# Start-up and tail scheduling of the fused LoRA FFN kernel: tensor-engine warm-up matmuls, earlier A-factor loads and split, earlier normalise, last store shared by two queues

A Trainium2 kernel in raw Bass, reviewed for correctness before it was run.

## The reference

~~~python
import numpy as np
import jax
import jax.numpy as jnp
def _softmax(x, axis=-1):
    return jax.nn.softmax(x, axis=axis)
def _gelu(x):
    return jax.nn.gelu(x, approximate=True)
def _silu(x):
    return jax.nn.silu(x)
def _sigmoid(x):
    return jax.nn.sigmoid(x)
def _layernorm(x, axis=-1, eps=1e-05):
    m = jnp.mean(x, axis=axis, keepdims=True)
    v = jnp.var(x, axis=axis, keepdims=True)
    return (x - m) / jnp.sqrt(v + eps)
def _scatter_add(tgt, idx, src, axis=0):
    return tgt.at[idx].add(src)
def _segment_sum(src, seg, n):
    return jax.ops.segment_sum(src, seg, n)
kernel_name = 'mk_adaln_ffn_d1_seqx_r8_79b45e'
def setup_inputs(seed: int=0):
    np.random.seed(seed)
    _w = jnp.asarray
    def _rec_inputs():
        import jax
        import jax.numpy as jnp
        _rk = jax.random.key(seed)
        x = 7.22e-05 + 1 * jax.random.normal(jax.random.fold_in(_rk, 1), (128, 32, 512), jnp.float32)
        _lenS = 32 - jax.random.randint(jax.random.fold_in(_rk, 7), (128,), 0, max(1, 32 // 4) + 1, jnp.int32)
        _lenS2 = 32 - jax.random.randint(jax.random.fold_in(_rk, 8), (128,), 0, max(1, 32 // 4) + 1, jnp.int32)
        itok_B_2_6 = jax.random.randint(jax.random.fold_in(_rk, 11), (128,), 2, 7, jnp.int32)
        return (x, itok_B_2_6)
    x, itok_B_2_6 = _rec_inputs()
    def _L0_cond_setup():
        import jax, jax.numpy as jnp
        import numpy as np
        B, N, H, F = (4, 64, 512, 1376)
        L, R, RANK = (1, 16, 16)
        SCALE = 0.5
        key = jax.random.key(seed)
        ks = jax.random.split(key, 12)
        nrm = lambda k, shape, fan: jax.random.normal(k, shape, jnp.float32) * fan ** (-0.5)
        inp = {'x': jax.random.normal(ks[0], (B, N, H), jnp.float32), 'W_gate': nrm(ks[1], (F, H), H), 'W_up': nrm(ks[2], (F, H), H), 'W_down': nrm(ks[3], (H, F), F), 'A_gate': nrm(ks[4], (L, R, RANK, H), H), 'B_gate': nrm(ks[5], (L, R, F, RANK), RANK), 'A_up': nrm(ks[6], (L, R, RANK, H), H), 'B_up': nrm(ks[7], (L, R, F, RANK), RANK), 'A_down': nrm(ks[8], (L, R, RANK, F), F), 'B_down': nrm(ks[9], (L, R, H, RANK), RANK), 'lora_indices': jax.random.randint(ks[10], (B,), 0, R), 'layer_idx': 0}
        return inp
    _L0_cond_all = _L0_cond_setup()
    _L0_cond_in = {k: v for k, v in _L0_cond_all.items() if k in ('W_gate', 'W_up', 'W_down', 'A_gate', 'B_gate', 'A_up', 'B_up', 'A_down', 'B_down')}
    del _L0_cond_all
    def _L0_ffn_setup():
        import jax, jax.numpy as jnp
        import numpy as np
        QUANT_LEVELS = jnp.array([-1.5, -0.5, 0.5, 1.5], dtype=jnp.float32)
        EPS = 1e-05
        key = jax.random.key(seed)
        k1, k2, k3 = jax.random.split(key, 3)
        B, S, D_IN, D_OUT = (4, 256, 512, 512)
        x = jax.random.normal(k1, (B, S, D_IN), dtype=jnp.float32)
        weight_2bit = jax.random.randint(k2, (D_OUT, D_IN), 0, 4, dtype=jnp.int32)
        weight_scale = jnp.ones((1,), dtype=jnp.float32)
        bias = jax.random.normal(k3, (D_OUT,), dtype=jnp.float32)
        return {'x': x, 'weight_2bit': weight_2bit, 'weight_scale': weight_scale, 'bias': bias}
    _L0_ffn_all = _L0_ffn_setup()
    _L0_ffn_in = {k: v for k, v in _L0_ffn_all.items() if k in ('weight_2bit', 'weight_scale', 'bias')}
    del _L0_ffn_all
    return {'x': x, 'itok_B_2_6': itok_B_2_6, 'L0_cond_W_gate': _L0_cond_in['W_gate'], 'L0_cond_W_up': _L0_cond_in['W_up'], 'L0_cond_W_down': _L0_cond_in['W_down'], 'L0_cond_A_gate': _L0_cond_in['A_gate'], 'L0_cond_B_gate': _L0_cond_in['B_gate'], 'L0_cond_A_up': _L0_cond_in['A_up'], 'L0_cond_B_up': _L0_cond_in['B_up'], 'L0_cond_A_down': _L0_cond_in['A_down'], 'L0_cond_B_down': _L0_cond_in['B_down'], 'L0_ffn_weight_2bit': _L0_ffn_in['weight_2bit'], 'L0_ffn_weight_scale': _L0_ffn_in['weight_scale'], 'L0_ffn_bias': _L0_ffn_in['bias']}
def reference(x, itok_B_2_6, L0_cond_W_gate, L0_cond_W_up, L0_cond_W_down, L0_cond_A_gate, L0_cond_B_gate, L0_cond_A_up, L0_cond_B_up, L0_cond_A_down, L0_cond_B_down, L0_ffn_weight_2bit, L0_ffn_weight_scale, L0_ffn_bias):
    import jax
    import jax.numpy as jnp
    def _L0_cond_ref(x, W_gate, W_up, W_down, A_gate, B_gate, A_up, B_up, A_down, B_down, lora_indices, layer_idx):
        import jax, jax.numpy as jnp
        import numpy as np
        B, N, H, F = (4, 64, 512, 1376)
        L, R, RANK = (1, 16, 16)
        SCALE = 0.5
        def lora_add(base, inp, A, B):
            Ab = A[layer_idx][lora_indices]
            Bb = B[layer_idx][lora_indices]
            t = jnp.einsum('bri,bni->bnr', Ab, inp)
            return base + jnp.einsum('bor,bnr->bno', Bb, t) * SCALE
        gate = lora_add(jnp.einsum('bnh,fh->bnf', x, W_gate), x, A_gate, B_gate)
        up = lora_add(jnp.einsum('bnh,fh->bnf', x, W_up), x, A_up, B_up)
        act = jax.nn.silu(gate) * up
        down = lora_add(jnp.einsum('bnf,hf->bnh', act, W_down), act, A_down, B_down)
        return down
    def _L0_ffn_ref(x, weight_2bit, weight_scale, bias):
        import jax, jax.numpy as jnp
        import numpy as np
        QUANT_LEVELS = jnp.array([-1.5, -0.5, 0.5, 1.5], dtype=jnp.float32)
        EPS = 1e-05
        x_abs_max = jnp.clip(jnp.max(jnp.abs(x), axis=-1, keepdims=True), EPS)
        x_norm = x / x_abs_max
        weight_float = QUANT_LEVELS[weight_2bit]
        out = jnp.einsum('bsd,od->bso', x_norm, weight_float)
        out = out * (x_abs_max * weight_scale)
        out = out + bias
        return out
    x = x + _L0_ffn_ref(_L0_cond_ref(x, L0_cond_W_gate, L0_cond_W_up, L0_cond_W_down, L0_cond_A_gate, L0_cond_B_gate, L0_cond_A_up, L0_cond_B_up, L0_cond_A_down, L0_cond_B_down, itok_B_2_6, 0), L0_ffn_weight_2bit, L0_ffn_weight_scale, L0_ffn_bias)
    return x
_drawn_inputs = setup_inputs
def setup_inputs(seed=0):
    import zlib
    import numpy as np
    out = dict(_drawn_inputs(seed))
    spreads = {}
    factors = {}
    for name, (base, spread) in spreads.items():
        noise = np.random.default_rng([zlib.crc32(name.encode()), seed]).standard_normal(out[name].shape)
        drawn = base * np.exp(spread * noise) if base else spread * noise
        out[name] = jnp.asarray(drawn.astype(out[name].dtype))
    for name, factor in factors.items():
        out[name] = (out[name] * factor).astype(out[name].dtype)
    return out
~~~

## The kernel before

This version passed the check below.

Parts that the change does not touch are left out, as marked.

~~~python
from contextlib import ExitStack
import numpy as np
import concourse.bass as bass
from concourse import mybir
F32 = mybir.dt.float32
F32R = mybir.dt.float32r
I32 = mybir.dt.int32
ALU = mybir.AluOpType
ACT = mybir.ActivationFunctionType
AX_X = mybir.AxisListType.X
P = 128
TOKENS = 4096
SEQ = 32
TILE = 256
TILES = TOKENS // TILE
BATCH = TOKENS // SEQ
ENTRIES = TILE // SEQ
SUBS = TILE // P
H = 512
KC = H // P
FF = 1376
FC = -(-FF // P)
FIRST_WIDTH = FF - (FC - 1) * P
WIDTHS = [FIRST_WIDTH] + (FC - 1) * [P]
STARTS = [sum(WIDTHS[:f]) for f in range(FC + 1)]
RANK = 16
LORAS = 16
SCALE = 0.5
PAIR = 2 * RANK
STACK = 3 * PAIR
EPS = 1e-5
AGU = 2 * KC * RANK
FIRST = 6
ROW = 2 * FF + H
PIECES = [(0, FIRST), (FIRST, FC)]
def piece_columns(piece):
    a, b = PIECES[piece]
    return 2 * STARTS[a], 2 * STARTS[b]
PLAN_COLUMNS_STEP = 8
PLAN_ORDER_STEP = 9
WQ_FROM = FC - KC
def wd_turn(f):
    return f + max(0, f - WQ_FROM)
def wq_turn(k):
    return WQ_FROM + 2 * k + 1
def build(nc, x_tok, x_feat, lora_index, places, pair_masks, w_gu, w_down, w_2bit, a_gu, a_down, b_rows, scale_col, bias_rows,
          block_mask_in, identity_in, out):
    with ExitStack() as ctx:
        def sb(name, shape, dt=F32):
            return ctx.enter_context(nc.sbuf_tensor(name, shape, dt))
        def ps(name, shape):
            return ctx.enter_context(nc.psum_tensor(name, shape, F32))
        def sem(name):
            return ctx.enter_context(nc.semaphore(name))
# ... lines 55 to 57 left out
        wq = sb("wq", [P, KC, H], F32R)
        x_raw = sb("x_raw", [P, ENTRIES, KC * SEQ])
        xs = sb("xs", [P, 2, KC, TILE], F32R)
        a_raw = sb("a_raw", [P, ENTRIES, AGU])
# ... lines 62 to 180 left out
        ffn_done = sem("ffn_done")
        def scratch(at, n):
            return b_raw[:, at:at + n]
        idx_places = scratch(0, BATCH + 1).bitcast(I32)
# ... lines 185 to 196 left out
        def chunk_gu(f):
            return STARTS[f] * 2 * KC, 2 * KC * WIDTHS[f]
        def a_raw_chunk(k, n):
            return a_raw[:, 0:n, k * 2 * RANK:(k + 1) * 2 * RANK].rearrange("p e (g r) -> p g e r", g=2)
        def a_split_chunk(part, k, n):
            if n == 2:
                return wgu_first[:, part, k, :, FIRST_WIDTH:P].rearrange("p g (e r) -> p g e r", e=n)
            return a_split[:, part, k, 0:2 * n * RANK].rearrange("p (g e r) -> p g e r", g=2, e=n)
        def ad_split_chunk(part, slot, n):
            return ad_split[:, slot, part * n * RANK:(part + 1) * n * RANK]
        def loras(pair):
            return 2 if pair else ENTRIES
        def b_piece_dmas(pair):
            return 4 if pair else ENTRIES
        x_by_chunk = x_raw[:, :, :].rearrange("p e (k t) -> p k e t", k=KC)
        def xs_split(part):
            return xs[:, part, :, :].rearrange("p k (e t) -> p k e t", e=ENTRIES)
        def plan_at(first_row, tile, e):
            half, at = divmod(e, ENTRIES // 2)
            row = first_row + 32 * half
            return plan[row:row + 1, bass.ds(tile * (ENTRIES // 2) + at, 1)]
        def entry_at(eng, tile, e):
            return eng.value_load(plan_at(0, tile, e), min_val=0, max_val=BATCH - 1)
        def lora_at(eng, tile, e):
            return eng.value_load(plan_at(64, tile, e), min_val=0, max_val=LORAS - 1)
        def load_x_entry(eng, tile, e):
            eng.dma_start(x_raw[:, e, :], x_feat[bass.ds(entry_at(eng, tile, e), 1), :, :]
                          .rearrange("a p n -> (a p) n")).then_inc(x_in, 16)
        def load_a(eng, idx, e, done):
            eng.dma_start(a_raw[:, e, :], a_gu[bass.ds(idx, 1), :, :].rearrange("a p n -> (a p) n")).then_inc(done, 16)
        def a_loads(tile, pair):
            return 16 * loras(pair) * (tile if pair else tile + 1)
        def load_wgu(eng, f):
            at, n = chunk_gu(f)
            if f >= 2:
                eng.wait_ge(wgu_lo, f - 1)
            eng.dma_start(stage_gu[:, f % 2, 0:n], w_gu[:, at:at + n]).then_inc(wgu_in[f % 2], 16)
        def load_wd(eng, f):
            n = wd_turn(f)
            if f >= 2:
                eng.wait_ge(wd_lo, f - 1 if f <= WQ_FROM else f)
            eng.dma_start(stage_d[0:WIDTHS[f], n % 2, :], w_down[STARTS[f]:STARTS[f + 1], :]
                          ).then_inc(wd_in[n % 2], 16)
        def pair_flag(eng):
            eng.wait_ge(plan_ready, 1)
            return eng.value_load(plan_flag, min_val=0, max_val=1)
        def wgu_chunk(part, f):
            if f == 0:
                return wgu_first[:, part, :, :, 0:FIRST_WIDTH]
            at, n = chunk_gu(f)
            at -= chunk_gu(1)[0]
            return wgu[:, part, at:at + n].rearrange("p (k g w) -> p k g w", k=KC, g=2)
        def stage_gu_chunk(f):
            return stage_gu[:, f % 2, 0:chunk_gu(f)[1]].rearrange("p (k g w) -> p k g w", k=KC, g=2)
        block = ctx.enter_context(nc.Block())
        @block.sync
        def _(sp):
            def load_x(tile, first_entry=0, end=ENTRIES):
                sp.wait_ge(x_lo, tile)
                for e in range(first_entry, end):
                    load_x_entry(sp, tile, e)
            def tile_loras(tile, pair):
                return [lora_at(sp, tile, e) for e in ((0, ENTRIES - 1) if pair else range(ENTRIES))]
            def gather_a(idx):
                for e in range(len(idx)):
                    load_a(sp, idx[e], e, a_in)
            def gather_rows(dst, idx, a, b, done):
                for copy in range(2 if len(idx) == 2 else 1):
# ... lines 265 to 281 left out
            def load_mask_gu(tile):
                if not (isinstance(tile, int) and tile == 0):
                    sp.wait_ge(t_masked, tile)
                sp.dma_start(mask_gu, pair_masks[bass.ds(first_run(tile), 1), :, :].rearrange("a p n -> (a p) n")
                             ).then_inc(mask_gu_in, 16)
            def load_mask_d(tile):
                if not (isinstance(tile, int) and tile == 0):
                    sp.wait_ge(td_masked, tile)
                sp.dma_start(mask_d, pair_masks[bass.ds(first_run(tile), 1), :, :]
                             .rearrange("a p n -> (a p) n")).then_inc(mask_d_in, 16)
            def rows_used(tile, piece):
                sp.wait_ge(b_lo, FC * (tile - 1) + PIECES[piece][1])
                sp.wait_ge(ad_ready, FC * (tile - 1) + PIECES[piece][1])
            def load_residual(tile):
                for e in range(ENTRIES):
                    s, at = e * SEQ // P, e * SEQ % P
                    sp.dma_start(x_res[at:at + SEQ, s, :], x_tok[bass.ds(entry_at(sp, tile, e), 1), :, :]
                                 .rearrange("a t n -> (a t) n")).then_inc(xres_in, 16)
            def load_wq(k):
                n = wq_turn(k)
                if k == 0:
                    sp.wait_ge(wd_lo, WQ_FROM)
                else:
                    sp.wait_ge(wq_ready, k)
                sp.dma_start(stage_d[:, n % 2, :].bitcast(I32), w_2bit[:, k, :]).then_inc(wd_in[n % 2], 16)
            def store(tile):
                for s in range(SUBS):
                    sp.wait_ge(out_ready, SUBS * tile + s + 1)
                    for at in range(0, P, SEQ):
                        entry = entry_at(sp, tile, (s * P + at) // SEQ)
                        sp.dma_start(out[bass.ds(entry, 1), :, :].rearrange("a t n -> (a t) n"),
                                     out_rows[at:at + SEQ, s, :]).then_inc(stored, 16)
            def whole_program(pair):
                idx = tile_loras(0, pair)
                if not pair:
                    sp.wait_ge(first_a_in, 32)
                    gather_a(idx)
                if pair:
                    load_mask_gu(0)
                else:
                    sp.dma_start(bd_raw[:, 0:TILE], block_mask_in).then_inc(mask_in, 16)
                    sp.dma_start(bd_raw[:, TILE:TILE + P], identity_in).then_inc(mask_in, 16)
                gather_b(idx, 0)
                gather_ad(idx, 0)
                if pair:
                    sp.dma_start(pair_identity, identity_in).then_inc(const_in, 16)
                sp.dma_start(wscale[:, :], scale_col).then_inc(const_in, 16)
# ... lines 329 to 369 left out
                sp.wait_ge(bd_ready, 1)
                gather_bd(idx)
                sp.wait_ge(wq_ready, KC)
                load_residual(0)
                with sp.Fori(2, TILES) as tile:
                    idx = tile_loras(tile, pair)
                    load_x(tile)
                    sp.wait_ge(a_ready, tile)
                    gather_a(idx)
                    if pair:
                        load_mask_gu(tile)
                        load_mask_d(tile - 1)
                    rows_used(tile, 0)
                    gather_b(idx, 0)
                    gather_ad(idx, 0)
                    store(tile - 2)
                    rows_used(tile, 1)
                    gather_b(idx, 1)
                    gather_ad(idx, 1)
                    sp.wait_ge(bd_ready, tile)
                    gather_bd(idx)
                    sp.wait_ge(stored, 16 * ENTRIES * (tile - 1))
                    load_residual(tile - 1)
                if pair:
                    load_mask_d(TILES - 1)
                store(TILES - 2)
                sp.wait_ge(stored, 16 * ENTRIES * (TILES - 1))
                load_residual(TILES - 1)
                store(TILES - 1)
                sp.wait_ge(stored, 16 * ENTRIES * TILES)
            sp.dma_start(idx_places, lora_index).then_inc(index_in, 16)
            sp.dma_start(number_places, places).then_inc(index_in, 16)
            sp.wait_ge(plan_steps, PLAN_ORDER_STEP)
            for e in range(0, ENTRIES, 2):
                load_x_entry(sp, 0, e)
            load_a(sp, lora_at(sp, 0, 0), 0, first_a_in)
            flag = pair_flag(sp)
            with sp.If(flag == 1):
                whole_program(True)
            with sp.Else():
                whole_program(False)
        @block.gpsimd
        def _(pool):
            def split_a(tile, pair):
                n = loras(pair)
                pool.wait_ge(t_done, tile)
                pool.wait_ge(a_in, a_loads(tile, pair))
                for k in range(KC):
                    pool.tensor_tensor(a_split_chunk(0, k, n), a_raw_chunk(k, n),
                                       ones[:, :, None, None].to_broadcast([P, 2, n, RANK]), ALU.mult
                                       ).then_inc(a_hi, 1)
                for k in range(KC):
                    pool.wait_ge(a_hi, KC * tile + k + 1)
                    last = pool.tensor_tensor(a_split_chunk(1, k, n), a_raw_chunk(k, n),
                                              a_split_chunk(0, k, n).bitcast(F32), ALU.subtract)
                last.then_inc(a_ready, 1)
            def split_bd(tile, pair):
# ... lines 427 to 435 left out
                pool.tensor_tensor(lo, bd_raw[0:rows_in, :], bd_split[0:rows_in, 0, :].bitcast(F32),
                                   ALU.subtract).then_inc(bd_ready, 1)
                if pair:
                    pool.wait_ge(bd_ready, tile + 1)
            def add_residual(tile):
                pool.wait_ge(xres_in, 16 * ENTRIES * (tile + 1))
                for s in range(SUBS):
                    pool.wait_ge(ffn_biased, SUBS * tile + s + 1)
                    pool.tensor_tensor(out_rows[:, s, :], x_res[:, s, :], out_rows[:, s, :], ALU.add
                                       ).then_inc(out_ready, 1)
            def place_mask_and_identity():
                pool.wait_ge(mask_in, 32)
                for columns, at in ((mask_columns, 0), (identity_columns, TILE)):
                    n = columns.shape[1]
                    pool.tensor_tensor(columns, bd_raw[:, at:at + n * SEQ].rearrange("p (e t) -> p e t", t=SEQ),
                                       ones[:, :, None].to_broadcast([P, n, SEQ]), ALU.mult).then_inc(mask_ready, 1)
            def whole_program(pair):
                if not pair:
# ... lines 454 to 471 left out
        def _(act):
            def split_hi_wgu(f):
                act.wait_ge(wgu_in[f % 2], 16 * (f // 2 + 1))
                nc.scalar.activation(wgu_chunk(0, f), stage_gu_chunk(f), ACT.Copy).then_inc(wgu_hi, 1)
            def split_hi_wd(f):
                w, n = WIDTHS[f], wd_turn(f)
                act.wait_ge(wd_in[n % 2], 16 * (n // 2 + 1))
                nc.scalar.activation(wd[0:w, 0, f, :], stage_d[0:w, n % 2, :], ACT.Copy).then_inc(wd_hi, 1)
            def split_hi_b(tile, f, pair):
                w = WIDTHS[f]
# ... lines 482 to 491 left out
            def drain_down(tile, s):
                act.wait_ge(blocks_done, SUBS * tile + s + 1)
                nc.scalar.activation(norm[:, s, :], ps_down[:, s, :], ACT.Copy).then_inc(drained, 1)
            def normalise(tile, s, source):
                act.wait_ge(rinv_ready, SUBS * tile + s + 1)
                nc.scalar.activation(norm[:, s, :], source[:, s, :], ACT.Copy, scale=rinv[:, s:s + 1]
                                     ).then_inc(norm_ready, 1)
            def split_hi_transposed(tile, s, ps_block):
# ... lines 500 to 502 left out
                nc.scalar.activation(dt_split[:, 0, :, :], ps_block.rearrange("p (k t) -> p k t", k=KC),
                                     ACT.Copy).then_inc(dt_hi, 1)
            def split_hi_t(tile, pair):
                act.wait_ge(t_masked, tile + 1)
                if not pair:
                    nc.scalar.activation(t_split[:, 0, :, :], t_psum, ACT.Copy).then_inc(t_hi, 1)
                    return
                for first_row, done in ((0, t_hi), (2 * PAIR, t_hi_again)):
# ... lines 511 to 518 left out
            def copy_first_up(tile, first):
                if not first:
                    act.wait_ge(act_done, FC * (tile - 1) + 1)
                nc.scalar.activation(up_full, ps_up[0:FIRST_WIDTH, 0, 0:TILE], ACT.Copy).then_inc(up_copied, 1)
            def copy_down_lora(tile):
                act.wait_ge(td_done, FC * (tile + 1))
                nc.scalar.activation(td_lo_part, ps_td[PAIR:2 * PAIR, 0:TILE], ACT.Copy).then_inc(td_copied, 1)
            def split_hi_down_lora(tile):
                act.wait_ge(td_masked, tile + 1)
# ... lines 528 to 538 left out
                    act.wait_ge(act_lo, FC * tile + f - 1)
                elif not first:
                    act.wait_ge(act_lo, FC * tile - f)
                nc.scalar.activation(act_full[0:w, f % 2, :], ps_gate[0:w, f % 2, 0:TILE], ACT.Silu
                                     ).then_inc(silu_done, 1)
            def split_hi_act(tile, f, first):
                w = WIDTHS[f]
                act.wait_ge(act_done, FC * tile + f + 1)
                if f >= 2:
                    act.wait_ge(down_done, FC * tile + f - 1)
                elif not first:
                    act.wait_ge(down_done, FC * tile - f)
                nc.scalar.activation(act_split[0:w, 0, f % 2, :], act_full[0:w, f % 2, :], ACT.Copy
                                     ).then_inc(act_hi, 1)
            def run_tile(tile, first, pair):
                act.wait_ge(x_in, 16 * ENTRIES * (tile + 1))
                if not first:
                    act.wait_ge(up_done, FC * tile)
                nc.scalar.activation(xs_split(0), x_by_chunk, ACT.Copy).then_inc(x_hi, 1)
                if first:
                    load_wgu(act, 2)
                    load_wd(act, 0)
                    load_wd(act, 1)
                    if pair:
                        act.wait_ge(first_a_in, 32)
                    else:
                        act.wait_ge(a_in, a_loads(0, pair))
                    for k in range(KC):
                        nc.scalar.activation(a_split_chunk(0, k, loras(pair)), a_raw_chunk(k, loras(pair)),
                                             ACT.Copy).then_inc(a_hi, 1)
                    split_hi_wgu(2)
                    split_hi_wd(0)
                    split_hi_wd(1)
                else:
                    split_hi_act(tile - 1, FC - 1, False)
                split_hi_b(tile, 0, pair)
                split_hi_b(tile, 1, pair)
                if pair:
                    copy_first_gate(tile, first)
                if pair and not first:
                    copy_down_lora(tile - 1)
                split_hi_t(tile, pair)
                if pair and not first:
                    split_hi_down_lora(tile - 1)
                if pair:
                    copy_first_up(tile, first)
                for f in range(FC):
                    if first and 0 < f < FC - 1:
                        split_hi_wd(f + 1)
                    if first and 0 < f < FC - 2:
                        split_hi_wgu(f + 2)
                    silu_gate(tile, f, first, pair)
                    if not first and f == 2:
                        split_hi_transposed(tile - 1, 0, ps_misc[:, :])
                    if f < FC - 2:
                        split_hi_b(tile, f + 2, pair)
                    if not first and f == 0:
                        for s in range(SUBS):
                            drain_down(tile - 1, s)
                    if f < FC - 1:
                        split_hi_act(tile, f, first)
                    if not first and f in (1, 2):
                        normalise(tile - 1, f - 1, norm)
                    if not first and f == 3:
                        split_hi_transposed(tile - 1, 1, ps_misc[:, :])
            act.wait_ge(ones_ready, 1)
            nc.scalar.activation(rinv[:, 0:1], ones[:, :], ACT.Silu).then_inc(table_ready, 1)
            for f in range(2):
                load_wgu(act, f)
            split_hi_wgu(0)
            split_hi_wgu(1)
            act.wait_ge(plan_steps, PLAN_ORDER_STEP)
            for e in range(1, ENTRIES, 2):
                load_x_entry(act, 0, e)
            load_a(act, lora_at(act, 0, ENTRIES - 1), 1, first_a_in)
            def whole_program(pair):
                run_tile(0, True, pair)
                with act.Fori(1, TILES) as tile:
                    run_tile(tile, False, pair)
                split_hi_act(TILES - 1, FC - 1, False)
                if pair:
                    copy_down_lora(TILES - 1)
                    split_hi_down_lora(TILES - 1)
                for s in range(SUBS):
                    normalise(TILES - 1, s, ps_down)
                for s in range(SUBS):
                    split_hi_transposed(TILES - 1, s, ps_last[s])
            flag = pair_flag(act)
            with act.If(flag == 1):
                whole_program(True)
            with act.Else():
                whole_program(False)
        @block.vector
        def _(dve):
            def split_lo_wgu(f):
                dve.wait_ge(wgu_hi, f + 1)
                nc.vector.tensor_tensor(wgu_chunk(1, f), stage_gu_chunk(f), wgu_chunk(0, f).bitcast(F32),
                                        ALU.subtract).then_inc(wgu_lo, 1)
            def split_lo_wd(f):
                w, n = WIDTHS[f], wd_turn(f)
                dve.wait_ge(wd_hi, f + 1)
                nc.vector.tensor_tensor(wd[0:w, 1, f, :], stage_d[0:w, n % 2, :], wd[0:w, 0, f, :].bitcast(F32),
                                        ALU.subtract).then_inc(wd_lo, 1)
            def convert_wq(k):
                n = wq_turn(k)
# ... lines 644 to 646 left out
            def split_lo_b(tile, f, pair):
                w = WIDTHS[f]
                at = 2 * STARTS[f]
                n = PAIR if pair else P
                lo = b_split[2 * PAIR:STACK, 0, f % 2, :, 0:w] if pair else b_split[:, 1, f % 2, :, 0:w]
# ... lines 652 to 655 left out
            def split_ad(tile, f, pair):
# ... lines 657 to 665 left out
                dve.wait_ge(ad_hi, FC * tile + f + 1)
                nc.vector.tensor_tensor(lo, raw, hi.bitcast(F32), ALU.subtract).then_inc(ad_ready, 1)
            def block_scales(tile, s, source):
                done = 2 * (SUBS * tile + s)
# ... lines 670 to 673 left out
                nc.vector.tensor_reduce(amax[:, s:s + 1], source[:, s, :], AX_X, ALU.max,
                                        apply_absolute_value=True).then_inc(amax_steps, 1)
                dve.wait_ge(amax_steps, done + 1)
                nc.vector.tensor_scalar(amax[:, s:s + 1], amax[:, s:s + 1], EPS, None, ALU.max
# ... lines 678 to 682 left out
            def split_lo_transposed(tile, s, ps_block):
                dve.wait_ge(dt_hi, SUBS * tile + s + 1)
                nc.vector.tensor_tensor(dt_split[:, 1, :, :], ps_block.rearrange("p (k t) -> p k t", k=KC),
                                        dt_split[:, 0, :, :].bitcast(F32), ALU.subtract).then_inc(dt_lo, 1)
            def mask_t(tile, pair):
                dve.wait_ge(t_done, tile + 1)
# ... lines 689 to 699 left out
            def split_lo_t(tile, pair):
                dve.wait_ge(t_hi, tile + 1)
                if pair:
                    nc.vector.tensor_tensor(t_split[PAIR:2 * PAIR, 0, :, :], t_full,
                                            t_split[0:PAIR, 0, :, :].bitcast(F32), ALU.subtract).then_inc(t_lo, 1)
                else:
                    nc.vector.tensor_tensor(t_split[:, 1, :, :], t_psum, t_split[:, 0, :, :].bitcast(F32),
                                            ALU.subtract).then_inc(t_lo, 1)
            def mask_down_lora(tile, pair):
                if pair:
# ... lines 710 to 719 left out
            def split_lo_down_lora(tile, pair):
                if pair:
                    dve.wait_ge(td_hi, tile + 1)
                    nc.vector.tensor_tensor(td_split[PAIR:2 * PAIR, 0, :], td_full,
                                            td_split[0:PAIR, 0, :].bitcast(F32), ALU.subtract).then_inc(td_ready, 1)
                else:
                    dve.wait_ge(td_masked, tile + 1)
                    nc.vector.tensor_copy(td_split[:, 0, :], td_psum).then_inc(td_hi, 1)
                    dve.wait_ge(td_hi, tile + 1)
                    nc.vector.tensor_tensor(td_split[:, 1, :], td_psum, td_split[:, 0, :].bitcast(F32),
                                            ALU.subtract).then_inc(td_ready, 1)
            def scale_and_bias(tile, s, ps_block):
                dve.wait_ge(xres_in, 16 * ENTRIES * (tile + 1))
                dve.wait_ge(ffn_scaled, SUBS * (tile + 1))
                dve.wait_ge(ffn_done, SUBS * tile + s + 1)
                nc.vector.scalar_tensor_tensor(out_rows[:, s, :], ps_block, ascale[:, s:s + 1], bias[:, :],
                                               ALU.mult, ALU.add).then_inc(ffn_biased, 1)
            def add_first_lora(tile):
# ... lines 738 to 743 left out
                dve.wait_ge(silu_done, FC * tile + 1)
                dve.wait_ge(up_summed, tile + 1)
                nc.vector.tensor_tensor(gate_full, up_full, gate_full, ALU.mult).then_inc(act_done, 1)
            def gate_times_up(tile, f):
                w = WIDTHS[f]
                dve.wait_ge(silu_done, FC * tile + f + 1)
                dve.wait_ge(up_done, FC * tile + f + 1)
                nc.vector.tensor_tensor(act_full[0:w, f % 2, :], ps_up[0:w, f % 2, 0:TILE],
                                        act_full[0:w, f % 2, :], ALU.mult).then_inc(act_done, 1)
            def split_lo_act(tile, f):
                w = WIDTHS[f]
                dve.wait_ge(act_hi, FC * tile + f + 1)
                nc.vector.tensor_tensor(act_split[0:w, 1, f % 2, :], act_full[0:w, f % 2, :],
                                        act_split[0:w, 0, f % 2, :].bitcast(F32), ALU.subtract).then_inc(act_lo, 1)
            def run_tile(tile, first, pair):
                dve.wait_ge(x_hi, tile + 1)
                nc.vector.tensor_tensor(xs_split(1), x_by_chunk, xs_split(0).bitcast(F32), ALU.subtract
                                        ).then_inc(x_lo, 1)
                if first:
                    for k in range(KC):
                        dve.wait_ge(a_hi, k + 1)
                        last = nc.vector.tensor_tensor(a_split_chunk(1, k, loras(pair)),
                                                       a_raw_chunk(k, loras(pair)),
                                                       a_split_chunk(0, k, loras(pair)).bitcast(F32), ALU.subtract)
                    last.then_inc(a_ready, 1)
                    split_lo_wgu(2)
                    split_lo_wd(0)
                    split_lo_wd(1)
                    if not pair:
                        dve.wait_ge(mask_ready, 2)
                else:
                    split_lo_act(tile - 1, FC - 1)
                split_lo_b(tile, 0, pair)
                split_lo_b(tile, 1, pair)
                mask_t(tile, pair)
                if not first:
                    mask_down_lora(tile - 1, pair)
                split_lo_t(tile, pair)
                if not first:
                    split_lo_down_lora(tile - 1, pair)
                split_ad(tile, 0, pair)
# ... lines 785 to 845 left out
            def whole_program(pair):
# ... lines 847 to 858 left out
                nc.vector.tensor_tensor(out_rows[:, 0, :], x_res[:, 0, :], out_rows[:, 0, :], ALU.add
                                        ).then_inc(out_ready, 1)
                scale_and_bias(TILES - 1, 1, ps_last[1])
                dve.wait_ge(ffn_biased, SUBS * TILES)
                nc.vector.tensor_tensor(out_rows[:, 1, :], x_res[:, 1, :], out_rows[:, 1, :], ALU.add
                                        ).then_inc(out_ready, 1)
            make_plan()
            split_lo_wgu(0)
# ... lines 867 to 873 left out
        def _(pe):
            HI, LO = 0, 1
            PASSES = [(HI, HI), (LO, HI), (HI, LO)]
# ... lines 877 to 895 left out
            def first_chunk_main(tile, first, pair):
                if not first:
                    pe.wait_ge(act_done, FC * tile)
                else:
                    pe.wait_ge(wgu_hi, 1)
                    pe.wait_ge(wgu_lo, 1)
                pe.wait_ge(x_hi, tile + 1)
                if pair:
                    pe.wait_ge(a_ready, tile + 1)
                order = [(HI, HI), (LO, HI), (HI, LO)]
                for n, (ws, xp) in enumerate(order):
                    if xp == LO:
                        pe.wait_ge(x_lo, tile + 1)
                    main_pass(ps_gate, 0, 0, ws, xp, n == 0, pair, pair and n == 2)
                    last = main_pass(ps_up, 0, 1, ws, xp, n == 0, pair, pair and n == 2)
# ... lines 911 to 976 left out
            def lora_b_down(tile, pair):
# ... lines 978 to 981 left out
                for s in range(SUBS):
                    if pair:
                        last = nc.tensor.matmul(ps_down[:, s, :], td_split[0:STACK, 0, s * P:(s + 1) * P],
                                                bd_split[0:STACK, 0, :], start=False, stop=True)
                    else:
                        for n, (tp, bp) in enumerate(PASSES):
                            last = nc.tensor.matmul(ps_down[:, s, :], td_split[:, tp, s * P:(s + 1) * P],
                                                    bd_split[:, bp, :], start=False, stop=(n == 2))
                    last.then_inc(blocks_done, 1)
            def transpose_block(tile, s, ps_block, pair):
                pe.wait_ge(norm_ready, SUBS * tile + s + 1)
                for k in range(KC):
                    last = nc.tensor.transpose(ps_block[:, k * P:(k + 1) * P], norm[:, s, k * P:(k + 1) * P],
                                               pair_identity if pair else general_identity)
                last.then_inc(transposed, 1)
            def ffn_block(tile, s, ps_block):
                pe.wait_ge(wq_ready, KC)
                pe.wait_ge(dt_lo, SUBS * tile + s + 1)
                for part in (HI, LO):
                    for k in range(KC):
                        last = nc.tensor.matmul(ps_block, dt_split[:, part, k, :], wq[:, k, :],
                                                start=(part == HI and k == 0), stop=(part == LO and k == KC - 1))
                last.then_inc(ffn_done, 1)
            def run_tile(tile, first, pair):
                first_chunk_main(tile, first, pair)
                if not first:
                    last_down(tile - 1, pair)
                slots_free(tile, 1, first, pair)
                project_main(ps_gate, 1, 0)
                project_main(ps_up, 1, 1, (0,))
                add_lora(tile, 0, pair)
                if not first:
                    lora_b_down(tile - 1, pair)
                project_main(ps_up, 1, 1, (1, 2))
                add_lora(tile, 1, pair)
                for f in range(2, FC):
                    gate(tile, f, first, pair)
                    project_main(ps_up, f, 1)
                    if f == 2:
                        lora_a_down(tile, 0, pair)
                        down(tile, 0, first)
                        if not first:
                            transpose_block(tile - 1, 0, ps_misc[:, :], pair)
                    project_lora(ps_up, f, 1, up_done, pair)
                    lora_a_down(tile, f - 1, pair)
                    down(tile, f - 1, first)
                    if not first and f == 3:
                        pe.wait_ge(ffn_biased, SUBS * tile - 1)
                        transpose_block(tile - 1, 1, ps_misc[:, :], pair)
                    if not first and f in (2, 4):
                        ffn_block(tile - 1, f // 2 - 1, ps_misc[:, :])
            def last_down(tile, pair):
                lora_a_down(tile, FC - 1, pair)
                down(tile, FC - 1, False)
            def whole_program(pair):
                run_tile(0, True, pair)
                with pe.Fori(1, TILES) as tile:
                    run_tile(tile, False, pair)
                last_down(TILES - 1, pair)
                lora_b_down(TILES - 1, pair)
                for s in range(SUBS):
                    transpose_block(TILES - 1, s, ps_last[s], pair)
                for s in range(SUBS):
                    ffn_block(TILES - 1, s, ps_last[s])
            pe.wait_ge(plan_steps, PLAN_COLUMNS_STEP)
            nc.tensor.matmul(ps_plan, plan_columns, one_hot, start=True, stop=True).then_inc(plan_gathered, 1)
            flag = pair_flag(pe)
            with pe.If(flag == 1):
                whole_program(True)
            with pe.Else():
                whole_program(False)
def kernel(x, itok_B_2_6, L0_cond_W_gate, L0_cond_W_up, L0_cond_W_down, L0_cond_A_gate, L0_cond_B_gate,
           L0_cond_A_up, L0_cond_B_up, L0_cond_A_down, L0_cond_B_down, L0_ffn_weight_2bit, L0_ffn_weight_scale,
           L0_ffn_bias):
    import concourse.bacc as bacc
    from concourse.bass_utils import run_bass_kernel_spmd
    a = np.asarray
    x_tok = a(x).reshape(BATCH, SEQ, H)
    x_feat = x_tok.reshape(BATCH, SEQ, KC, P).transpose(0, 3, 2, 1).reshape(BATCH, P, KC * SEQ)
    def by_chunk(gate, up):
        return [np.stack([gate[..., a:b], up[..., a:b]], axis=-2) for a, b in zip(STARTS, STARTS[1:])]
# ... lines 1063 to 1089 left out
    for name, v in [("x_tok", x_tok), ("x_feat", x_feat), ("lora_index", index_rows),
# ... lines 1091 to 1096 left out
        args.append(nc.dram_tensor(name, v.shape, mybir.dt.from_np(v.dtype), kind="ExternalInput").ap())
    args.append(nc.dram_tensor("out", (BATCH, SEQ, H), F32, kind="ExternalOutput").ap())
# ... lines 1099 to 1102 left out
~~~

## The change

The change shortens the first and last tiles. The tensor engine runs 24 throwaway matmuls into the idle `ps_misc` bank once weights and the first x data are arriving, so that its clock is up before the real work starts. The LoRA A rows are loaded and split ahead of x, and `normalise` moves earlier in the scalar engine's chunk loop so that the transposes can start sooner. The last tile's store is divided between the sync and scalar queues.

~~~diff
--- before.py
+++ after.py
@@ -35,8 +35,9 @@
 PIECES = [(0, FIRST), (FIRST, FC)]
 def piece_columns(piece):
     a, b = PIECES[piece]
     return 2 * STARTS[a], 2 * STARTS[b]
+WARM_UP = 24
 PLAN_COLUMNS_STEP = 8
 PLAN_ORDER_STEP = 9
 WQ_FROM = FC - KC
 def wd_turn(f):
@@ -236,8 +237,15 @@
             if f >= 2:
                 eng.wait_ge(wd_lo, f - 1 if f <= WQ_FROM else f)
             eng.dma_start(stage_d[0:WIDTHS[f], n % 2, :], w_down[STARTS[f]:STARTS[f + 1], :]
                           ).then_inc(wd_in[n % 2], 16)
+        def store(eng, tile, rows_from=(0, SEQ, 2 * SEQ, 3 * SEQ)):
+            for s in range(SUBS):
+                eng.wait_ge(out_ready, SUBS * tile + s + 1)
+                for at in rows_from:
+                    entry = entry_at(eng, tile, (s * P + at) // SEQ)
+                    eng.dma_start(out[bass.ds(entry, 1), :, :].rearrange("a t n -> (a t) n"),
+                                  out_rows[at:at + SEQ, s, :]).then_inc(stored, 16)
         def pair_flag(eng):
             eng.wait_ge(plan_ready, 1)
             return eng.value_load(plan_flag, min_val=0, max_val=1)
         def wgu_chunk(part, f):
@@ -303,15 +311,8 @@
                     sp.wait_ge(wd_lo, WQ_FROM)
                 else:
                     sp.wait_ge(wq_ready, k)
                 sp.dma_start(stage_d[:, n % 2, :].bitcast(I32), w_2bit[:, k, :]).then_inc(wd_in[n % 2], 16)
-            def store(tile):
-                for s in range(SUBS):
-                    sp.wait_ge(out_ready, SUBS * tile + s + 1)
-                    for at in range(0, P, SEQ):
-                        entry = entry_at(sp, tile, (s * P + at) // SEQ)
-                        sp.dma_start(out[bass.ds(entry, 1), :, :].rearrange("a t n -> (a t) n"),
-                                     out_rows[at:at + SEQ, s, :]).then_inc(stored, 16)
             def whole_program(pair):
                 idx = tile_loras(0, pair)
                 if not pair:
                     sp.wait_ge(first_a_in, 32)
@@ -381,9 +382,9 @@
                         load_mask_d(tile - 1)
                     rows_used(tile, 0)
                     gather_b(idx, 0)
                     gather_ad(idx, 0)
-                    store(tile - 2)
+                    store(sp, tile - 2)
                     rows_used(tile, 1)
                     gather_b(idx, 1)
                     gather_ad(idx, 1)
                     sp.wait_ge(bd_ready, tile)
@@ -391,19 +392,19 @@
                     sp.wait_ge(stored, 16 * ENTRIES * (tile - 1))
                     load_residual(tile - 1)
                 if pair:
                     load_mask_d(TILES - 1)
-                store(TILES - 2)
+                store(sp, TILES - 2)
                 sp.wait_ge(stored, 16 * ENTRIES * (TILES - 1))
                 load_residual(TILES - 1)
-                store(TILES - 1)
+                store(sp, TILES - 1, (0, SEQ))
                 sp.wait_ge(stored, 16 * ENTRIES * TILES)
             sp.dma_start(idx_places, lora_index).then_inc(index_in, 16)
             sp.dma_start(number_places, places).then_inc(index_in, 16)
             sp.wait_ge(plan_steps, PLAN_ORDER_STEP)
+            load_a(sp, lora_at(sp, 0, 0), 0, first_a_in)
             for e in range(0, ENTRIES, 2):
                 load_x_entry(sp, 0, e)
-            load_a(sp, lora_at(sp, 0, 0), 0, first_a_in)
             flag = pair_flag(sp)
             with sp.If(flag == 1):
                 whole_program(True)
             with sp.Else():
@@ -550,23 +551,24 @@
                     act.wait_ge(down_done, FC * tile - f)
                 nc.scalar.activation(act_split[0:w, 0, f % 2, :], act_full[0:w, f % 2, :], ACT.Copy
                                      ).then_inc(act_hi, 1)
             def run_tile(tile, first, pair):
+                if first:
+                    if pair:
+                        act.wait_ge(first_a_in, 32)
+                    else:
+                        act.wait_ge(a_in, a_loads(0, pair))
+                    for k in range(KC):
+                        nc.scalar.activation(a_split_chunk(0, k, loras(pair)), a_raw_chunk(k, loras(pair)),
+                                             ACT.Copy).then_inc(a_hi, 1)
                 act.wait_ge(x_in, 16 * ENTRIES * (tile + 1))
                 if not first:
                     act.wait_ge(up_done, FC * tile)
                 nc.scalar.activation(xs_split(0), x_by_chunk, ACT.Copy).then_inc(x_hi, 1)
                 if first:
                     load_wgu(act, 2)
                     load_wd(act, 0)
                     load_wd(act, 1)
-                    if pair:
-                        act.wait_ge(first_a_in, 32)
-                    else:
-                        act.wait_ge(a_in, a_loads(0, pair))
-                    for k in range(KC):
-                        nc.scalar.activation(a_split_chunk(0, k, loras(pair)), a_raw_chunk(k, loras(pair)),
-                                             ACT.Copy).then_inc(a_hi, 1)
                     split_hi_wgu(2)
                     split_hi_wd(0)
                     split_hi_wd(1)
                 else:
@@ -589,17 +591,17 @@
                         split_hi_wgu(f + 2)
                     silu_gate(tile, f, first, pair)
                     if not first and f == 2:
                         split_hi_transposed(tile - 1, 0, ps_misc[:, :])
+                    if not first and f in (1, 2):
+                        normalise(tile - 1, f - 1, norm)
                     if f < FC - 2:
                         split_hi_b(tile, f + 2, pair)
                     if not first and f == 0:
                         for s in range(SUBS):
                             drain_down(tile - 1, s)
                     if f < FC - 1:
                         split_hi_act(tile, f, first)
-                    if not first and f in (1, 2):
-                        normalise(tile - 1, f - 1, norm)
                     if not first and f == 3:
                         split_hi_transposed(tile - 1, 1, ps_misc[:, :])
             act.wait_ge(ones_ready, 1)
             nc.scalar.activation(rinv[:, 0:1], ones[:, :], ACT.Silu).then_inc(table_ready, 1)
@@ -607,11 +609,11 @@
                 load_wgu(act, f)
             split_hi_wgu(0)
             split_hi_wgu(1)
             act.wait_ge(plan_steps, PLAN_ORDER_STEP)
+            load_a(act, lora_at(act, 0, ENTRIES - 1), 1, first_a_in)
             for e in range(1, ENTRIES, 2):
                 load_x_entry(act, 0, e)
-            load_a(act, lora_at(act, 0, ENTRIES - 1), 1, first_a_in)
             def whole_program(pair):
                 run_tile(0, True, pair)
                 with act.Fori(1, TILES) as tile:
                     run_tile(tile, False, pair)
@@ -622,8 +624,9 @@
                 for s in range(SUBS):
                     normalise(TILES - 1, s, ps_down)
                 for s in range(SUBS):
                     split_hi_transposed(TILES - 1, s, ps_last[s])
+                store(act, TILES - 1, (2 * SEQ, 3 * SEQ))
             flag = pair_flag(act)
             with act.If(flag == 1):
                 whole_program(True)
             with act.Else():
@@ -755,18 +758,19 @@
                 dve.wait_ge(act_hi, FC * tile + f + 1)
                 nc.vector.tensor_tensor(act_split[0:w, 1, f % 2, :], act_full[0:w, f % 2, :],
                                         act_split[0:w, 0, f % 2, :].bitcast(F32), ALU.subtract).then_inc(act_lo, 1)
             def run_tile(tile, first, pair):
-                dve.wait_ge(x_hi, tile + 1)
-                nc.vector.tensor_tensor(xs_split(1), x_by_chunk, xs_split(0).bitcast(F32), ALU.subtract
-                                        ).then_inc(x_lo, 1)
                 if first:
                     for k in range(KC):
                         dve.wait_ge(a_hi, k + 1)
                         last = nc.vector.tensor_tensor(a_split_chunk(1, k, loras(pair)),
                                                        a_raw_chunk(k, loras(pair)),
                                                        a_split_chunk(0, k, loras(pair)).bitcast(F32), ALU.subtract)
                     last.then_inc(a_ready, 1)
+                dve.wait_ge(x_hi, tile + 1)
+                nc.vector.tensor_tensor(xs_split(1), x_by_chunk, xs_split(0).bitcast(F32), ALU.subtract
+                                        ).then_inc(x_lo, 1)
+                if first:
                     split_lo_wgu(2)
                     split_lo_wd(0)
                     split_lo_wd(1)
                     if not pair:
@@ -1002,8 +1006,10 @@
                         last = nc.tensor.matmul(ps_block, dt_split[:, part, k, :], wq[:, k, :],
                                                 start=(part == HI and k == 0), stop=(part == LO and k == KC - 1))
                 last.then_inc(ffn_done, 1)
             def run_tile(tile, first, pair):
+                if first:
+                    warm_up()
                 first_chunk_main(tile, first, pair)
                 if not first:
                     last_down(tile - 1, pair)
                 slots_free(tile, 1, first, pair)
@@ -1042,8 +1048,14 @@
                 for s in range(SUBS):
                     transpose_block(TILES - 1, s, ps_last[s], pair)
                 for s in range(SUBS):
                     ffn_block(TILES - 1, s, ps_last[s])
+            def warm_up():
+                pe.wait_ge(wgu_hi, 2)
+                pe.wait_ge(x_in, 16)
+                for _ in range(WARM_UP):
+                    nc.tensor.matmul(ps_misc[:, 0:TILE], wgu_chunk(HI, 1)[:, 0, 0, :], wgu_chunk(HI, 1)[:, 0, :, :],
+                                     start=True, stop=True)
             pe.wait_ge(plan_steps, PLAN_COLUMNS_STEP)
             nc.tensor.matmul(ps_plan, plan_columns, one_hot, start=True, stop=True).then_inc(plan_gathered, 1)
             flag = pair_flag(pe)
             with pe.If(flag == 1):
~~~

## The check

The check is the build for the chip, then a run in the instruction-level simulator with its race detector on. The run must end, and the outputs must be finite and agree with the reference within bounds. The ways it can end:

A. it passes
B. a data race: two accesses to the same memory (SBUF, PSUM or DRAM) that nothing orders, a PSUM bank conflict among them
C. a semaphore race: a wait that different increments can meet, or an increment or clear that is not ordered with a wait and can change what the wait sees
D. deadlock or hang: instructions wait on each other for ever, whether the build finds the cycle, the simulator stops, or the run times out
E. NaN or inf turns up in an output or on the way
F. wrong values: finite, but they differ from the reference by more than the check allows
G. a read of memory that was never written or still holds another tile's data, or an access out of bounds
H. the build refuses the kernel: no space, an operand or instruction that the hardware rules do not allow, or a check of the builder such as low-precision accumulation
I. the chip stops the program with an error

## The review, before the run

**`x_in`, new waiter on the tensor engine.** `warm_up` adds `pe.wait_ge(x_in, 16)`. For tile 0, `load_x_entry` is called for entries 0, 2, 4, 6 on sync and 1, 3, 5, 7 on scalar. Each call ends in `.then_inc(x_in, 16)`. Nothing orders these eight DMAs, so `x_in` climbs to 128 in no fixed order.

The existing consumer waits for the full sum, `16 * ENTRIES * (tile + 1)` = 128, which only all eight can produce. A threshold of 16 can be met by any one of the eight. On the chip it can also be met by partial engine counts of several. The Trainium skill's page "DMA: Bandwidth & Descriptors" says a wait on a semaphore shared by in-flight DMAs can pass before the intended transfer has landed.

The matmuls read no x data, so no value depends on which DMA arrives first. The race detector judges the semaphore, however, not the purpose of the wait. The visible rest of the kernel avoids this shape:
- `wgu_in[f % 2]` and `wd_in[n % 2]` alternate between two semaphores.
- `first_a_in` is waited on at 32, and `mask_in` at 32.
- `stored` and `xres_in` are waited on only at full tile sums.

The same wait is also unordered with tile 1's `x_in` increments. Those follow `x_lo`, which does not depend on this wait of the tensor engine. This is the place that deserves the least trust.

**`ps_misc` during warm-up.** Visible users of `ps_misc` are the transposes, `split_hi_transposed` and `ffn_block`, all under `not first`. `ps_plan` may share a bank, but `pair_flag(pe)` waits for `plan_ready` before `whole_program`. The 24 writes come from one in-order engine with `start=True, stop=True`, so no accumulation group stays open. Safe.

**Warm-up operands.** `wgu_hi >= 2` covers chunk 1, and only the scalar engine increments it, in order. Chunk 1 HI has 4·2·128 = 1024 columns. The stationary slice is [128,128], the moving slice is [128,2,128], and the output is 256 wide. The element counts agree, and a builder objection to rank is unlikely. The data is finite float32r.

**A split before x.** The scalar engine issues its own A load and x loads, then waits on `first_a_in` 32, or on `a_in` 128 in the general program. Sync reaches `gather_a` without needing `x_hi`, so no cycle arises. The vector engine was reordered to match: `a_hi` 1 to 4 first, then `x_hi`. `a_ready` still gets one increment on tile 0.

**Last store.** Sync takes rows 0 and 32 and scalar takes rows 64 and 96, for both sub-blocks: 4 + 4 = 8 DMAs. The final wait of 16·8·16 = 2048 therefore counts exactly. The scalar increments cannot disturb sync's wait for 16·8·15. They need `out_ready` 31, which needs `xres_in` for the last tile, and `load_residual(TILES - 1)` comes after that wait. `out_ready` also orders the reads of `out_rows`.

**Earlier `normalise`.** At f = 1 it now precedes `split_hi_b(tile, 3)` and `split_hi_act(tile, 1)`. It waits on `rinv_ready`, which needs the vector engine's `block_scales`. `drain_down` has already run at f = 0. A cycle would need the vector engine to run `split_lo_b(tile, 3)` or later work before `block_scales(tile - 1, 0)`. That vector loop is not shown, so a small hang risk remains, and it would appear only in tile 1. At f = 2, `normalise` for s = 1 follows `split_hi_transposed` and touches a different slice of `norm`.

**Numerics.** No arithmetic on the output path changed.

Chances: A 19%, B 4%, C 64%, D 7%, E 1%, F 1%, G 1%, H 3%, I 0%.

Forecast: C

## The result

The version failed with a semaphore race.

~~~text
SemaphoreRace: PE (I-5748) waits for semaphore $116 x_in >= 16, which can be met by Activation (I-3879) (incremented it to 16) and also by SP (I-110) (incremented it to 96): on hardware the wait may pass after either.
~~~

## The repair

A later version passed the same check. Against the failing version:

~~~diff
--- before.py
+++ after.py
@@ -1044,20 +1044,19 @@
                 with pe.Fori(1, TILES) as tile:
                     run_tile(tile, False, pair)
                 last_down(TILES - 1, pair)
                 lora_b_down(TILES - 1, pair)
                 for s in range(SUBS):
                     transpose_block(TILES - 1, s, ps_last[s], pair)
                 for s in range(SUBS):
                     ffn_block(TILES - 1, s, ps_last[s])
             def warm_up():
-                pe.wait_ge(wgu_hi, 2)
-                pe.wait_ge(x_in, 16)
+                pe.wait_ge(wgu_lo, 2)
                 for _ in range(WARM_UP):
                     nc.tensor.matmul(ps_misc[:, 0:TILE], wgu_chunk(HI, 1)[:, 0, 0, :], wgu_chunk(HI, 1)[:, 0, :, :],
                                      start=True, stop=True)
             pe.wait_ge(plan_steps, PLAN_COLUMNS_STEP)
             nc.tensor.matmul(ps_plan, plan_columns, one_hot, start=True, stop=True).then_inc(plan_gathered, 1)
             flag = pair_flag(pe)
             with pe.If(flag == 1):
                 whole_program(True)
             with pe.Else():
~~~

## Why

The fault is one line in the new `warm_up`: `pe.wait_ge(x_in, 16)`. The semaphore `x_in` counts the x loads, and for tile 0 two queues issue them. Sync loads entries 0, 2, 4 and 6 with `for e in range(0, ENTRIES, 2):`. Scalar loads entries 1, 3, 5 and 7 with `for e in range(1, ENTRIES, 2):`. Each load goes through `load_x_entry`, which ends in `.then_inc(x_in, 16)`.

That gives eight increments of 16, and a full count of 8 · 16 = 128. No line orders the four sync transfers against the four scalar transfers. A threshold of 16 is therefore reached by whichever transfer lands first, and the code does not fix which one that is.

The tool's message states this. In the simulated run a scalar-queue transfer, "Activation (I-3879)", brought the count to 16. The sync-queue transfer I-110 brought it to 96, as the sixth to land. By the message, the wait can be met by either one, and on hardware it may pass after either. The checker rejects a wait that different, unordered increments can satisfy.

The older wait on the same semaphore is sound. `act.wait_ge(x_in, 16 * ENTRIES * (tile + 1))` asks for 128 on tile 0, and only all eight transfers together reach that sum. The version before the change shared `x_in` between the same two queues and passed. Sharing the semaphore is thus not the fault. Waiting on part of the shared sum is.

The repair changes two things in `warm_up`:

- It deletes `pe.wait_ge(x_in, 16)`. This removes the ambiguous wait, and it is the part that cures the reported race. The warm-up matmuls read only `wgu_chunk(HI, 1)`, so nothing they use depended on x.
- It replaces `pe.wait_ge(wgu_hi, 2)` with `pe.wait_ge(wgu_lo, 2)`. The message names only `x_in`, so this line is not needed to explain the failure. It still protects the operand. In the printed code `wgu_lo` is incremented only by the vector engine, in `split_lo_wgu`. That function first waits on `dve.wait_ge(wgu_hi, f + 1)`, so the low part of chunk 1 comes after its high part. The new wait makes the warm-up start after a later point in the weight preparation than `wgu_hi` alone would.

The repair is a cure and does not merely hide the report. The order that the operands need is still enforced by a wait with a definite producer, and the wait with several possible producers is gone. Deleting the `x_in` line alone and keeping `wgu_hi` would be the smallest repair; that was not run.

All other edits of the change stand untouched in the version that passed: the earlier A loads and split, the earlier `normalise`, and the final store divided between sync and scalar. They have nothing to do with the failure, and under this check they caused no other.

The evidence leaves some points open. It does not show whether the message comes from the pair program or the general one; `warm_up` is called in both. It does not show why the tool chose the increment to 96 as its example. With only four x loads on the scalar queue for tile 0, at least two of the first six to land came from sync, so I-110 was not sync's first to land.

## On a chip

On the printed code the harm would be to timing only: the warm-up could start after any one x load, or after partial counts of several, since the Trainium skill's page "DMA: Bandwidth & Descriptors" says each participating engine adds its own increment and that intermediate values of a semaphore do not tell which bytes have landed. The matmuls read weights ordered by `wgu_hi` and no x data, and the real work waits on `x_hi`, so the code shows no path to wrong values; none of this was run on a chip.

## The review in hindsight

The review forecast C and named the line. The deciding step was to set the new threshold against the sum that existing waits use: "A threshold of 16 can be met by any one of the eight." It counted four loads on each queue and a full sum of 128, and found no line ordering them. It then kept apart two questions: whether a value depends on the wait, which it does not, and whether the wait has one definite cause, which it lacks.

The hang risk it left open for the earlier `normalise` was reasonable, because that vector loop is left out above. The repaired version keeps that edit and passes, which closes the doubt for this check. Its side remark that the wait is unordered with tile 1's `x_in` increments cannot be confirmed, because the sync lines that load tile 1 are left out and the message does not name tile 1; the forecast did not need it. No other flaw in the argument shows.

## What to carry to other kernels

When a change adds a wait on a semaphore that several DMAs or several queues increment, compare the threshold with the full sum of every increment that may be in flight. Unless something orders the increments, a threshold below that sum can be met by different transfers; here the race detector objected even though the waiting code reads none of the data. If the wait serves only to place work in time, look for a semaphore that one engine raises in order to take its place, as `wgu_lo` does in the repair, and check that the order the operands need is still enforced.
